# A change to a kernel

A Trainium2 kernel in raw Bass. Each change is traced through the code before it is run; then its result is given, and at the end why.

## The inputs

The reference program's inputs, by name, type and shape:

~~~text
x: float32 [128, 64, 1024]
itok_B_0_7: int32 [128]
itok_B_0_23: int32 [128]
itok_B_3_7: int32 [128]
itok_B_78_3631: int32 [128]
L0_cond_W: float32 [1024, 1024]
L0_cond_Wr: float32 [8, 1024]
L0_cond_A: float32 [8, 16, 1024]
L0_cond_B: float32 [8, 1024, 16]
L1_cond_W: float32 [1024, 1024]
L1_cond_b: float32 [1024]
L1_cond_lora_As: float32 [32, 1024, 16]
L1_cond_lora_Bs: float32 [32, 16, 1024]
L2_cond_weight: float32 [8, 1024, 1024]
L3_cond_log_dt: float32 [64]
L3_cond_C: float32 [64, 64, 2]
L3_cond_log_A_real: float32 [64, 64]
L3_cond_A_imag: float32 [64, 64]
L3_cond_D: float32 [64]
~~~

## The kernel

This version passes the check below. Parts that the changes do not touch are left out, as marked.

~~~python
from contextlib import ExitStack
import concourse.bass as bass
from concourse import mybir
ALU = mybir.AluOpType
ACT = mybir.ActivationFunctionType
AX = mybir.AxisListType
F32 = mybir.dt.float32
F32R = mybir.dt.float32r
I32 = mybir.dt.int32
U32 = mybir.dt.uint32
BF16 = mybir.dt.bfloat16
P = 128
BATCHES, STEPS, D = 128, 64, 1024
KB = D // P
EXPERTS0, RANK = 8, 16
ADAPTERS = 32
ER = EXPERTS0 * RANK
EXPERTS2 = 8
TOK = 512
TILES = BATCHES * STEPS // TOK
TB = TOK // STEPS
SUB = TOK // P
# ... lines 23 to 29 stand in the diff
PLACES = 2 * SLOTS
T_READ, T_WRITE, T_PAR, T_RANK, T_FREE = 0, 144, 288, 360, 432
T_EXPERT, T_COUNT, T_SLOTS = 440, 448, 449
T_WIDTH = 450
FULL = BATCHES // 2
NS = 64
QN, RN = 32, 32
# ... lines 37 to 44 left out
def both(nc, name, shape, ctx):
    return (ctx.enter_context(nc.sbuf_tensor(name + "_hi", shape, F32R)),
            ctx.enter_context(nc.sbuf_tensor(name + "_lo", shape, F32R)))
# ... lines 48 to 52 left out
def scope(nc):
    ctx = ExitStack()
    def sb(name, shape, dt=F32):
        return ctx.enter_context(nc.sbuf_tensor(name, shape, dt))
    def ps(name, shape):
        return ctx.enter_context(nc.psum_tensor(name, shape, F32))
    def sem(name):
        return ctx.enter_context(nc.semaphore(name))
    return ctx, sb, ps, sem
TABLES = 15
def products_phase(nc, keep, across, io):
    ctx, sb, ps, sem = scope(nc)
    QW = D + ADAPTERS * RANK
    NCH = QW // HALF
    with ctx:
        s_parts = [both(nc, f"s{i}", [P, KB, P], ctx) for i in range(2)]
        pa = sb("pa", [P, ADAPTERS, KB + 1, RANK])
        prod = sb("prod", [P, 2, D])
        q_hi, q_lo = both(nc, "q", [P, KB, QW], ctx)
        q_raw = raw_under(nc, "q_raw", [P, KB, QW])
        s_raw = [sb(f"s_raw{i}", [P, KB, P]) for i in range(2)]
        ones = sb("ones", [P, P])
        before = sb("before", [P, P])
# ... lines 76 to 81 stand in the diff
        lang_i = sb("lang_i", [P, BATCHES], I32)
        lang = sb("lang", [P, BATCHES])
        langs = sb("langs", [P, STEPS])
# ... lines 85 to 131 left out
        consts_ready = sem("consts_ready")
# ... lines 133 to 140 left out
        with nc.Block() as block:
            @block.sync
            def _(sp):
# ... lines 144 to 148 left out
                for j in range(KB):
                    sp.dma_start(q_raw[:, j, 0:D], io["w1t"][j]).then_inc(q_loaded[j], 16)
                    sp.dma_start(q_raw[:, j, D:QW], io["a1"][j]).then_inc(q_loaded[j], 16)
                    if j == 1:
                        load_s(1, 1)
                halves = [(0, NS), (NS, 2 * NS)]
                for lo, hi in halves:
                    sp.dma_start(lar[lo:hi, :], io["log_a"]).then_inc(tables_loaded, 16)
                    sp.dma_start(aim[lo:hi, :], io["a_imag"]).then_inc(tables_loaded, 16)
                    sp.dma_start(cre[lo:hi, :], io["c"][0]).then_inc(tables_loaded, 16)
                    sp.dma_start(cim[lo:hi, :], io["c"][1]).then_inc(tables_loaded, 16)
                sp.dma_start(ldt[:], io["log_dt"].to_broadcast([P, STEPS])).then_inc(tables_loaded, 16)
                sp.dma_start(lang_i[:], io["lang"].to_broadcast([P, BATCHES])).then_inc(tables_loaded, 16)
# ... lines 162 to 172 left out
                for c in range(XC):
                    sp.dma_start(across["x0_raw"][:, c * XK:(c + 1) * XK, :],
                                 io["xt"][0, :, c * XK:(c + 1) * XK, :]).then_inc(across["x_loaded"][c], 16)
                for rows, blocks in ((KB, slice(0, KB)), (KB + 1, slice(KB, KB + 1))):
                    sp.wait_ge(a_copied, 2 + rows)
                    sp.dma_start(io["pa"].rearrange("s p (k r) -> p s k r", r=RANK)[:, :, blocks, :],
# ... lines 179 to 181 left out
            def _(pool):
                n = [0]
                def step(ins):
                    n[0] += 1
                    ins.then_inc(pool_step, 1)
                    pool.wait_ge(pool_step, n[0])
                ident = keep["ident"]
                step(pool.memset(ones[:], 1.0))
                step(pool.affine_select(out=keep["ident"][:], in_=ones[:], pattern=[[-1, P]], base=0,
                                        channel_multiplier=1, compare_op=ALU.is_equal, fill=0.0))
# ... lines 192 to 209 left out
                step(pool.iota(iota_f[:], [[1, 144]], base=0, channel_multiplier=0,
                          allow_small_or_imprecise_dtypes=True))
                step(pool.iota(iota_p[:], [[0, 1]], base=0, channel_multiplier=1,
                          allow_small_or_imprecise_dtypes=True))
                step(pool.iota(keep["iota8"][:], [[1, 8]], base=0, channel_multiplier=0,
                          allow_small_or_imprecise_dtypes=True))
                step(pool.iota(keep["lq"][:, 0, :], [[1, 32]], base=0, channel_multiplier=0,
                          allow_small_or_imprecise_dtypes=True))
                step(pool.iota(keep["lq"][:, 1, :], [[RN, 32]], base=0, channel_multiplier=0,
                          allow_small_or_imprecise_dtypes=True))
                step(pool.affine_select(out=keep["anti"][:], in_=ones[:], pattern=[[1, P]], base=1 - P,
                                   channel_multiplier=1, compare_op=ALU.is_equal, fill=0.0))
                step(pool.affine_select(out=before[:], in_=ones[:], pattern=[[1, P]], base=0,
                                   channel_multiplier=-1, compare_op=ALU.is_gt, fill=0.0))
# ... lines 224 to 235 stand in the diff
            @block.scalar
            def _(act):
                def split_s(m, par, last=False):
                    if last:
# ... lines 240 to 243 left out
                    act.copy(s_parts[par][0][:], s_raw[par][:]).then_inc(s_hi_ready, 1)
                def take_m(m, par, n):
                    act.wait_ge(block_done, m + 2)
                    act.wait_ge(m_stored[par], 16 * n)
                    act.copy(prod[:, par, :], p_g[par][:, 0:D]).then_inc(m_copied, 1)
# ... lines 249 to 251 left out
                act.sem_inc(m_copied, 2)
                act.sem_inc(m_stored[0], 16)
                act.sem_inc(m_stored[1], 16)
                act.wait_ge(s_diag, 1)
                act.copy(s_parts[0][0][:], s_raw[0][:]).then_inc(s_hi_ready, 1)
                for j in range(KB):
                    act.wait_ge(q_diag, j + 1)
                    act.copy(q_hi[:, j, :], q_raw[:, j, :]).then_inc(q_hi_ready, 1)
                for m in range(KB):
                    split_s(m + 1, (m + 1) % 2, last=(m == KB - 1))
                    take_m(m, m % 2, m // 2 + 1)
                    if m == 0:
                        act.wait_ge(tables_loaded, 16 * TABLES)
                        act.wait_ge(consts_ready, 1)
# ... lines 266 to 276 left out
            def _(dve):
                def rest_s(m, par):
                    dve.wait_ge(s_hi_ready, m + 1)
                    dve.tensor_tensor(s_parts[par][1][:], s_raw[par][:], s_parts[par][0][:], ALU.subtract
                                      ).then_inc(s_ready, 1)
                def take_a(m, par):
                    dve.wait_ge(block_done, m + 2)
                    dst = pa[:, :, bass.ds(m, 1), :].rearrange("p s a r -> p s (a r)")
                    dve.tensor_copy(dst, p_g[par][:, D:QW].rearrange("p (s r) -> p s r", r=RANK)
                                    ).then_inc(a_copied, 1)
                counts = {}
                def step(ins, signal=dve_step):
                    counts[signal] = counts.get(signal, 0) + 1
                    ins.then_inc(signal, 1)
                    dve.wait_ge(signal, counts[signal])
# ... lines 292 to 397 left out
                def state_coefficients():
# ... lines 399 to 416 left out
                    step(dve.tensor_tensor(co[:, CI, :], co[:, CI, :], sk[:, T2, :], ALU.subtract))
# ... lines 418 to 420 left out
                dve.sem_inc(a_copied, 2)
                dve.sem_inc(s_ready, 2)
                rest_s(0, 0)
                for j in range(KB):
                    dve.wait_ge(q_hi_ready, j + 1)
                    dve.tensor_tensor(q_lo[:, j, :], q_raw[:, j, :], q_hi[:, j, :], ALU.subtract
                                      ).then_inc(q_ready, 1)
                for m in range(KB):
                    rest_s(m + 1, (m + 1) % 2)
                    take_a(m, m % 2)
                    if m == 0:
                        dve.wait_ge(tables_loaded, 16 * TABLES)
                        dve.wait_ge(consts_ready, 1)
# ... lines 434 to 437 left out
            def _(pe):
                def product(m, par, first=False):
# ... lines 440 to 442 left out
                    hi, lo = s_parts[par]
                    for j in range(KB):
                        if first:
                            pe.wait_ge(q_ready, j + 1)
                        for w, q, start, stop in ((hi, q_hi, j == 0, False), (hi, q_lo, False, False),
                                                  (lo, q_hi, False, j == KB - 1)):
                            for n in range(NCH):
                                last = pe.matmul(p_g[par][:, n * HALF:(n + 1) * HALF], w[:, j, :],
                                                 q[:, j, n * HALF:(n + 1) * HALF], start=start, stop=stop)
                    last.then_inc(block_done, 1)
                pe.sem_inc(block_done, 1)
                product(0, 0, first=True)
# ... lines 455 to 467 left out
def layers01_phase(nc, keep, across, io):
    ctx, sb, ps, sem = scope(nc)
    with ctx:
        x_parts = [(sb("x0_hi", [P, KB, TOK], F32R), across["x0_lo"])]
        m_hi, m_lo = both(nc, "m01", [P, KB + 1, D], ctx)
        m_raw = raw_under(nc, "m01_raw", [P, KB + 1, D])
        x_parts.append(both(nc, "x1", [P, KB, TOK], ctx))
        x_raw = [across["x0_raw"], raw_under(nc, "x1_raw", [P, KB, TOK])]
# ... lines 476 to 490 stand in the diff
        topi = sb("topi", [P, SUB, 8], U32)
        topf = sb("topf", [P, SUB, 2])
        wt = sb("wt", [P, 5, SUB])
        turns = sb("turns", [P, 3, HT, QN])
        decay = sb("decay", [P, 2, HT, QN])
        whole = scratch[:, 0:3 * HT * QN].rearrange("p (i h q) -> p i h q", i=3, h=HT)
        acoef = turns[:, 1]
        kout = decay[0:QN, 0]
        p_out = [ps(f"p_out{i}", [P, TOK]) for i in range(4)]
        p_tok = [ps(f"p_tok{i}", [P, TOK]) for i in range(2)]
        p_h1 = ps("p_h1", [P, TOK])
        p_gt = ps("p_gt", [P, TOK])
        fixed_loaded = sem("fixed_loaded")
# ... lines 504 to 514 left out
        pa_hi_ready = sem("pa_hi_ready")
        pa_ready = sem("pa_ready")
        b_hi_ready = sem("b_hi_ready")
        b_ready = sem("b_ready")
        ranks_done = sem("ranks_done")
        out_done = sem("out_done")
# ... lines 521 to 523 left out
        lo_copied = sem("lo_copied")
        tok_taken = sem("tok_taken")
# ... lines 526 to 530 left out
        h1_product = sem("h1_product")
        h1_hi_ready = sem("h1_hi_ready")
        g_ready = sem("g_ready")
        h1_ready = sem("h1_ready")
# ... lines 535 to 542 left out
        k_step = sem("k_step")
        k_parts = sem("k_parts")
        k_copied = sem("k_copied")
        dve_passed = sem("dve_passed")
# ... lines 547 to 554 stand in the diff
        def raw_chunk(par, c):
            return x_raw[par][:, c * XK:(c + 1) * XK, :]
        with nc.Block() as block:
            @block.sync
            def _(sp):
                def adapters_of(t):
                    return [sp.value_load(adapter[0:1, bass.ds(t * TB + b, 1)], min_val=0,
# ... lines 562 to 574 stand in the diff
                                     ).then_inc(b_loaded, 16)
                def load_x(t, par):
                    sp.wait_ge(out_done, t * KB)
                    for c in range(XC):
                        sp.dma_start(raw_chunk(par, c),
# ... lines 580 to 586 stand in the diff
                    sp.dma_start(first_pa_raw[b // 4][:, b % 4, :],
                                 io["pa"][bass.ds(slots[b], 1)].rearrange("a p c -> p (a c)")).then_inc(pa_loaded, 16)
                sp.wait_ge(across["m_stored"][0], 16 * 6)
# ... lines 590 to 601 stand in the diff
                    ahead(2 * i + 2, 0)
                ahead(TILES - 1, 1)
                sp.wait_ge(out_done, TILES * KB)
                first = sp.value_load(keep["tbl"][0:1, T_EXPERT:T_EXPERT + 1], min_val=0, max_val=EXPERTS2 - 1)
                for k in range(KB):
                    sp.dma_start(across["w2_raw"][:, k, :], io["w2t"][bass.ds(first, 1), k].rearrange("a p c -> p (a c)")
# ... lines 608 to 641 stand in the diff
                        "h (q r) -> q h r", q=QN), kout).then_inc(k_stored, 16)
                    pool.wait_ge(k_stored, 16 * (t + 1))
                    pool.sem_inc(k_free, 1)
                pool.sem_inc(k_free, 1)
                split_pa(0, first=True)
# ... lines 647 to 653 left out
            def _(act):
                def x_hi(t, par, chunks):
                    for c in chunks:
                        act.wait_ge(x_loaded[c], t * 16 + 16)
                        act.copy(x_chunk(par, 0, c), raw_chunk(par, c)).then_inc(x_hi_ready, 1)
                def m_hi_parts(blocks):
                    for n in blocks:
                        act.wait_ge(m_loaded[n], 16)
                        act.copy(m_hi[:, n, :], m_raw[:, n, :]).then_inc(m_hi_ready, 1)
                def gates(t, first=False):
# ... lines 664 to 670 stand in the diff
                    act.activation(wt[:, 1, :], wt[:, 0, :], ACT.Exp, bias=keep["zero"][:]).then_inc(exp_ready, 1)
                def take(t, o):
                    act.wait_ge(out_done, t * KB + o + KB + 1)
                    act.wait_ge(out_stored[o % 2], t * (KB // 2) * 16 + (o // 2 + 1) * 16)
                    act.activation(x2_out[:, o % 2, :], p_out[o % 4][:], ACT.Identity,
                                   bias=keep["b1"][:, o:o + 1]).then_inc(out_copied, 1)
                    act.wait_ge(out_copied, t * KB + o + 5)
                    act.dma_start(io["x2"][bass.ds(t * TB, TB), :, o, :].rearrange("b p n -> p b n"),
                                  x2_out[:, o % 2, :].rearrange("p (b n) -> p b n", b=TB)
                                  ).then_inc(out_stored[o % 2], 16)
                def waves(t):
                    act.wait_ge(k_phases, t + 1)
                    act.activation(turns[:], turns[:], ACT.Sin, bias=keep["zero"][:], scale=TWO_PI).then_inc(k_waves, 1)
# ... lines 684 to 691 stand in the diff
                        if o == 3:
                            waves(t)
                act.sem_inc(out_copied, 4)
                act.sem_inc(out_stored[0], 16)
                act.sem_inc(out_stored[1], 16)
                x_hi(0, 0, range(XC))
                act.wait_ge(fixed_loaded, 32)
                act.copy(fixed[:, :, 0], fixed_raw).then_inc(fixed_hi_ready, 1)
                gates(0, first=True)
# ... lines 701 to 705 left out
                tile(TILES - 1, 1, ahead=False)
# ... lines 707 to 709 left out
            def _(dve):
                def x_lo(t, par):
                    for c in range(XC):
                        dve.wait_ge(x_hi_ready, t * XC + c + 1)
                        dve.tensor_tensor(x_chunk(par, 1, c), raw_chunk(par, c), x_chunk(par, 0, c),
                                          ALU.subtract).then_inc(x_ready, 1)
                def m_lo_parts(blocks):
                    for n in blocks:
                        dve.wait_ge(m_hi_ready, n + 1)
                        dve.tensor_tensor(m_lo[:, n, :], m_raw[:, n, :], m_hi[:, n, :], ALU.subtract
                                          ).then_inc(m_ready, 1)
                def take_tokens(t, first=False):
# ... lines 722 to 732 stand in the diff
                GATE_STEPS = 10 + 2 * SUB
                def gates(t):
                    n = [0]
                    def step(ins, signal=None):
                        if signal is not None:
                            ins.then_inc(signal, 1)
                            dve.wait_ge(signal, t + 1)
                        else:
                            n[0] += 1
                            ins.then_inc(dve_step, 1)
                            dve.wait_ge(dve_step, t * GATE_STEPS + n[0])
                    bias = keep["gate_bias"][:, bass.ds(t * SUB, SUB), :]
                    wide = [P, SUB, 8]
                    iota8 = keep["iota8"][:, None, :].to_broadcast(wide)
                    step(dve.tensor_tensor(lg[:, 1], ranks0[:, :, 0:8], bias, ALU.add))
                    for s in range(SUB):
                        dve.sem_inc(dve_passed, 1)
                        step(dve.max(top[:, s, :], lg[:, 1, s, :]))
                        dve.sem_inc(dve_passed, 1)
                        step(dve.max_index(topi[:, s, :], top[:, s, :], lg[:, 1, s, :]))
                    step(dve.tensor_tensor(wt[:, 0, :], top[:, :, 1], top[:, :, 0], ALU.subtract), gap_ready)
                    step(dve.tensor_copy(topf[:], topi[:, :, 0:2]))
                    step(dve.tensor_tensor(lg[:, 0], iota8, topf[:, :, 0:1].to_broadcast(wide), ALU.is_equal))
                    step(dve.tensor_tensor(lg[:, 1], iota8, topf[:, :, 1:2].to_broadcast(wide), ALU.is_equal))
# ... lines 757 to 760 left out
                    step(dve.tensor_tensor(lg[:, 0], lg[:, 0], wt[:, 3, :, None].to_broadcast(wide), ALU.mult))
                    step(dve.tensor_tensor(lg[:, 1], lg[:, 1], wt[:, 4, :, None].to_broadcast(wide), ALU.mult))
                    step(dve.tensor_tensor(lg[:, 2], lg[:, 0], lg[:, 1], ALU.add))
                    h0 = ranks0[:, :, 8:FW].rearrange("p s (e r) -> p s e r", r=RANK)
                    step(dve.scalar_tensor_tensor(h0, h0, 2.0, lg[:, 2, :, :, None].to_broadcast([P, SUB, 8, RANK]),
                                                  ALU.mult, ALU.mult), gexp_ready)
                    assert n[0] == GATE_STEPS, n[0]
                def parts(product, hi, lo, product_ready, hi_ready, ready, t):
                    product.then_inc(product_ready, 1)
                    dve.wait_ge(product_ready, t + 1)
                    dve.tensor_copy(hi, scratch).then_inc(hi_ready, 1)
                    dve.wait_ge(hi_ready, t + 1)
                    dve.tensor_tensor(lo, scratch, hi, ALU.subtract).then_inc(ready, 1)
                    dve.wait_ge(ready, t + 1)
                def gated(t, par):
                    dve.wait_ge(gates_turned, t + 1)
                    dve.tensor_copy(g_parts[par][0][:], p_gt[:]).then_inc(g_hi_ready, 1)
                    dve.wait_ge(g_hi_ready, t + 1)
                    dve.tensor_tensor(g_parts[par][1][:], p_gt[:], g_parts[par][0][:], ALU.subtract
                                      ).then_inc(g_ready, 1)
# ... lines 781 to 788 stand in the diff
                def k_angles(t):
                    co = keep["co"][:, :, bass.ds(t * HT, HT)]
                    dve.wait_ge(k_free, t + 1)
                    for i, which in enumerate((0, 1, 1)):
                        dve.tensor_tensor(turns[:, i], co[:, UF, :, None].to_broadcast(wide),
                                          keep["lq"][:, which, None, :].to_broadcast(wide), ALU.mult
                                          ).then_inc(k_step, 1)
                    for i in range(2):
                        dve.tensor_tensor(decay[:, i], co[:, DRE, :, None].to_broadcast(wide),
                                          keep["lq"][:, i, None, :].to_broadcast(wide), ALU.mult
# ... lines 799 to 804 left out
                    dve.tensor_scalar(whole, turns[:], ROUND, ROUND, ALU.add, ALU.subtract).then_inc(k_step, 1)
                    dve.wait_ge(k_step, t * K_STEPS + K_STEPS)
                    dve.tensor_tensor(turns[:], turns[:], whole, ALU.subtract).then_inc(k_phases, 1)
                def k_tables(t):
# ... lines 809 to 814 left out
                    for i, part in ((1, CR), (2, CI)):
                        dve.tensor_tensor(turns[:, i], turns[:, i], co[:, part, :, None].to_broadcast(wide),
# ... lines 817 to 819 left out
                def k_take(t):
                    dve.wait_ge(k_done, t + 1)
                    dve.tensor_copy(kout, p_gt[0:QN, 0:HT * RN].rearrange(
                        "q (h r) -> q h r", r=RN)).then_inc(k_copied, 1)
                    dve.wait_ge(k_copied, t + 1)
                    dve.tensor_tensor(kout[0:1, :, 0], kout[0:1, :, 0], keep["dskip"][:, bass.ds(t * HT, HT)],
# ... lines 826 to 831 stand in the diff
                    if ahead:
                        take_tokens(t + 1)
                        gates(t + 1)
                    k_tables(t)
                    if ahead:
# ... lines 837 to 842 stand in the diff
                dve.tensor_tensor(fixed[:, :, 1], fixed_raw, fixed[:, :, 0], ALU.subtract).then_inc(fixed_ready, 1)
                dve.wait_ge(zeros_ready, 1)
                take_tokens(0, first=True)
# ... lines 846 to 852 left out
                tile(TILES - 1, 1, ahead=False)
            @block.tensor
            def _(pe):
                def three(out, w_hi, w_lo, v_hi, v_lo, start=False, stop=False):
                    pe.matmul(out, w_hi, v_hi, start=start, stop=False)
                    pe.matmul(out, w_hi, v_lo, start=False, stop=False)
                    return pe.matmul(out, w_lo, v_hi, start=False, stop=stop)
                def first_products(t, par):
                    x_hi, x_lo = x_parts[par]
# ... lines 862 to 878 stand in the diff
                    pe.wait_ge(tok_taken, t * (2 * SUB) + (2 * SUB + 4))
                    for s in range(SUB):
                        pe.matmul(p_h1[:, s * P:(s + 1) * P], ranks1_by_token[:, s, :], keep["ident"][:],
                                  start=(s == 0), stop=False)
                def kernel_rows(t):
                    pe.wait_ge(k_coefs, t + 1)
                    pe.sem_inc(pe_passed, 1)
                    for h in range(HT):
                        last = pe.matmul(p_gt[0:QN, h * RN:(h + 1) * RN], acoef[:, h, :], turns[:, 0, h, :],
                                         start=True, stop=True)
                    last.then_inc(k_done, 1)
                def turn_gates(t):
                    pe.wait_ge(gexp_ready, t + 1)
                    for s in range(SUB):
                        last = pe.transpose(p_gt[:, s * P:(s + 1) * P], ranks0[:, s, 8:FW], keep["ident"][:])
# ... lines 894 to 901 stand in the diff
                        if ahead and o == 3:
                            first_products(t + 1, 1 - par)
                        if ahead and o == 4:
                            turn_ranks(t + 1)
                        if ahead and o == 5:
                            turn_gates(t + 1)
                        if ahead and o == 7:
# ... lines 909 to 911 left out
                        cols = slice(o * P, (o + 1) * P)
                        out = p_out[o % 4][:]
                        pe.wait_ge(out_copied, t * KB + o + 1)
# ... lines 915 to 926 stand in the diff
                first_products(0, 0)
                turn_ranks(0)
                turn_gates(0)
# ... lines 930 to 935 left out
                tile(TILES - 1, 1, ahead=False)
def layer2_phase(nc, keep, across, io):
    ctx, sb, ps, sem = scope(nc)
    with ctx:
        w_lo = sb("w2_lo", [P, 2, KB, D], F32R)
        w_hi = sb("w2_hi", [P, 2, KB, D], F32R)
        w_raw = sb("w2_raw", [P, 4, D])
        x_raw = sb("x2_raw", [P, 2, 2, KB, STEPS])
        x_parts = [both(nc, f"x2_{i}", [P, KB, P], ctx) for i in range(2)]
        x3_out = sb("x3_out", [P, 2, D])
        p_out = [ps(f"p_x3_{i}", [P, 2 * HALF]) for i in range(4)]
# ... lines 947 to 956 left out
        pool_passed = sem("pool_passed2")
# ... lines 958 to 965 left out
        with nc.Block() as block:
# ... lines 967 to 984 left out
            def _(pool):
                def expert(u, par):
# ... lines 987 to 996 left out
                    for k in range(KB):
                        pool.wait_ge(w_loaded[k % 4], u * 32 + (k // 4 - 1) * 16)
                        raw = w_raw[:, k % 4, :]
# ... lines 1000 to 1002 left out
                        pool.sem_inc(pool_passed, 1)
# ... lines 1004 to 1010 left out
                pool.sem_inc(w_chunk, 4)
# ... lines 1012 to 1023 left out
            def _(act):
                def x_hi(s, par, n):
                    act.wait_ge(x_loaded[par], n * 32)
                    act.wait_ge(slot_done, s)
                    act.copy(x_parts[par][0][:].rearrange("p k (b n) -> p b k n", b=2), x_raw[:, par]
                             ).then_inc(x_hi_ready, 1)
                def take(s, par, n):
# ... lines 1031 to 1034 left out
                    act.copy(x3_out[:, par, 0:HALF], p_out[par][:, 0:HALF]).then_inc(left_copied, 1)
# ... lines 1036 to 1040 left out
                act.sem_inc(left_copied, 4)
                for n in range(2):
                    act.sem_inc(stored[n], 32)
                for k in range(KB):
# ... lines 1045 to 1049 left out
                    act.copy(w_hi[:, 0, k, :], first_raw[k]).then_inc(first_hi, 1)
# ... lines 1051 to 1066 left out
            def _(dve):
                def x_lo(s, par):
                    dve.wait_ge(x_hi_ready, s + 1)
                    hi, lo = [part[:].rearrange("p k (b n) -> p b k n", b=2) for part in x_parts[par]]
                    dve.tensor_tensor(lo, x_raw[:, par], hi, ALU.subtract).then_inc(x_ready, 1)
                def take(s, par, n):
                    dve.wait_ge(slot_done, s + 2)
                    dve.wait_ge(stored[par], n * 32)
                    dve.tensor_copy(x3_out[:, par, HALF:D], p_out[par][:, HALF:D]).then_inc(right_copied, 1)
                dve.sem_inc(x_ready, 2)
                dve.sem_inc(right_copied, 4)
# ... lines 1078 to 1096 left out
            def _(pe):
                def slot(s, par):
# ... lines 1099 to 1103 left out
                    x_hi, x_lo = x_parts[par]
                    for n in range(2):
                        out = p_out[par][:, n * HALF:(n + 1) * HALF]
                        cols = slice(n * HALF, (n + 1) * HALF)
                        for k in range(KB):
                            if n == 0:
                                pe.wait_ge(w_chunk, rank * KB + (k + 5))
                            hi = w_hi[:, bass.ds(wpar, 1), k, cols].rearrange("p a c -> p (a c)")
                            lo = w_lo[:, bass.ds(wpar, 1), k, cols].rearrange("p a c -> p (a c)")
                            pe.matmul(out, x_hi[:, k, :], hi, start=(k == 0), stop=False)
                            pe.matmul(out, x_hi[:, k, :], lo, start=False, stop=False)
                            last = pe.matmul(out, x_lo[:, k, :], hi, start=False, stop=(k == KB - 1))
                    last.then_inc(slot_done, 1)
                pe.sem_inc(slot_done, 1)
# ... lines 1118 to 1124 left out
def layer3_phase(nc, keep, io):
    ctx, sb, ps, sem = scope(nc)
    with ctx:
# ... lines 1128 to 1144 left out
        pool_passed = sem("pool_passed3")
# ... lines 1146 to 1151 left out
        with nc.Block() as block:
# ... lines 1153 to 1167 left out
            def _(pool):
                pool.iota(iota_l[:], [[1, D]], base=0, channel_multiplier=0,
                          allow_small_or_imprecise_dtypes=True).then_inc(iota_ready, 1)
                pool.sem_inc(t_ready, 2)
                def split(h, par, n):
                    pool.wait_ge(t_loaded[par], 16 * n)
                    pool.wait_ge(y_done, h + 1)
                    pool.sem_inc(pool_passed, 1)
# ... lines 1176 to 1183 left out
            def _(act):
# ... lines 1185 to 1193 left out
                for n in range(2):
                    act.sem_inc(stored[n], 16)
# ... lines 1196 to 1207 left out
            def _(dve):
# ... lines 1209 to 1222 left out
                dve.sem_inc(u_ready, 2)
                dve.sem_inc(masked_ready, 2)
                dve.sem_inc(out_ready, 4)
# ... lines 1226 to 1240 left out
            def _(pe):
                def turn(h, par, x_slot, n):
                    pe.wait_ge(x_loaded[x_slot], 16 * n)
                    pe.wait_ge(u_ready, h + 1)
                    for k in range(KB):
                        last = pe.transpose(p_u[par][:, k * P:(k + 1) * P], x_raw[:, x_slot, k * P:(k + 1) * P],
                                            keep["ident"][:])
                    last.then_inc(turned, 1)
                def convolve(h, par):
# ... lines 1250 to 1254 left out
                    for k in range(KB):
                        for w, t in ((u_hi, t_hi), (u_hi, t_lo), (u_lo, t_hi)):
                            for bank in range(k * P // HALF, D // HALF):
                                lo, hi = max(k * P, bank * HALF), (bank + 1) * HALF
                                first = k == 0 and w is u_hi and t is t_hi
                                done = (k + 1) * P == hi if k >= KB // 2 else (bank == 0 and k == KB // 2 - 1)
                                last = pe.matmul(p_y[par][:, lo:hi], w[:, k, :], t[:, lo - k * P:hi - k * P],
                                                 start=first, stop=done and w is u_lo)
                    last.then_inc(y_done, 1)
                pe.sem_inc(y_done, 2)
# ... lines 1265 to 1274 left out
def bass_cond_resid(nc, io, phases=5):
    ctx = ExitStack()
    with ctx:
        def sb(name, shape, dt=F32):
            return ctx.enter_context(nc.sbuf_tensor(name, shape, dt))
        keep = {
# ... lines 1281 to 1287 stand in the diff
            "zero": sb("zero", [P, 1]),
            "adapter": sb("adapter", [1, BATCHES], I32),
            "tbl": sb("tbl", [1, T_WIDTH], I32),
# ... lines 1291 to 1295 left out
        across = {
            "a_stored": ctx.enter_context(nc.semaphore("a_stored")),
            "m_stored": [ctx.enter_context(nc.semaphore(f"m_stored{i}")) for i in range(2)],
            "x_loaded": [ctx.enter_context(nc.semaphore(f"x_loaded{i}")) for i in range(XC)],
            "w2_loaded": [ctx.enter_context(nc.semaphore(f"first_w2_loaded{k}")) for k in range(KB)],
            "w2_raw": nc.alloc_sbuf_tensor_at("first_w2_raw", [P, KB, D], F32, offset=nc.sbuf_base),
        }
        with nc.sbuf_tensor("x0_lo", [P, KB, TOK], F32R) as x0_lo:
            across["x0_lo"] = x0_lo
            across["x0_raw"] = raw_under(nc, "x0_raw", [P, KB, TOK])
# ... lines 1306 to 1312 left out
def kernel(**inputs):
# ... lines 1314 to 1317 left out
    arrays = {
        "xt": a["x"].reshape(TILES, TOK, KB, P).transpose(0, 3, 2, 1),
# ... lines 1320 to 1326 left out
        "fixed": np.concatenate([
            a["L0_cond_Wr"].reshape(EXPERTS0, KB, P).transpose(2, 1, 0),
            a["L0_cond_A"].reshape(ER, KB, P).transpose(2, 1, 0)], axis=2),
        "w1t": a["L1_cond_W"].T.reshape(KB, P, D),
        "b1": a["L1_cond_b"].reshape(KB, P).T,
        "a1": a["L1_cond_lora_As"].transpose(1, 0, 2).reshape(KB, P, ADAPTERS * RANK),
        "b1r": a["L1_cond_lora_Bs"],
        "w2t": a["L2_cond_weight"].transpose(0, 2, 1).reshape(EXPERTS2, KB, P, KB, P)[..., ::-1]
        .reshape(EXPERTS2, KB, P, D),
# ... lines 1336 to 1343 left out
    io = {name: nc.dram_tensor(name + "_dram", value.shape, mybir.dt.from_np(value.dtype), kind="ExternalInput").ap()
          for name, value in arrays.items()}
    io["out"] = nc.dram_tensor("out_dram", (BATCHES, STEPS, D), F32, kind="ExternalOutput").ap()
    for name, shape in (("m01", (KB + 1, P, D)), ("pa", (ADAPTERS, P, AW)), ("x2", (BATCHES, P, KB, STEPS)),
                        ("x3", (PLACES, STEPS, D)), ("kpad", (STEPS, KROW))):
        io[name] = nc.dram_tensor(name + "_dram", shape, F32, kind="Internal").ap()
    k = io["kpad"]
    io["toeplitz"] = bass.AP(tensor=k.tensor, offset=0, ap=[[KROW, STEPS], [1, P], [1, D]])
# ... lines 1352 to 1354 left out
~~~

## The check

Each version is built for the chip and then run in the instruction-level simulator with its race detector on. The run must end, and the outputs must be finite and agree with the reference within bounds. A version can fail by a data race, a semaphore race, a deadlock, NaN or inf, wrong values, a read of memory that it has not written, or a refusal by the build. The simulator fills memory that was never written with NaN and refuses most reads of bytes that still belong to an earlier tile. The race detector takes semaphore waits and drains, with what follows from them, as order. Queue order serves between TensorE's matmuls and transposes, except in the row-tile case below; on another engine it does not order a compute instruction's write after an earlier compute instruction's read, whatever the distance. It also counts as data races, when nothing orders them, two engines on one PSUM bank and 32-partition quadrant, reads included; two matmuls from different row tiles of one tiling mode into one bank and quadrant; and two Pool instructions in which different Q7 cores both read or both write the same 16 partitions, the cores being counted from each operand's start partition. A wait on an engine's compute instruction covers its earlier compute instructions. Most reads of SBUF or PSUM bytes last written under another tensor's name are refused, padding included.

## Change 1, to the kernel above

~~~diff
--- before.py
+++ after.py
@@ -23,7 +23,10 @@
 AW = (KB + 1) * RANK
 HALF = 512
 FW = EXPERTS0 + ER
-TW = FW + TB // 2 * RANK
+PW = 2 * RANK
+TW = FW + 2 * PW
+WIN = FW + PW
+HALF_TOK = TOK // 2
 XK = 2
 XC = KB // XK
 SLOTS = (BATCHES + EXPERTS2) // 2
@@ -76,6 +79,7 @@
         zrow = sb("zrow", [STEPS, P])
         iota_f = sb("iota_f", [P, 144])
         iota_p = sb("iota_p", [P, 1])
+        own_low = sb("own_low", [P, TB])
         tri = sb("tri", [P, 8, 8])
         eid_i = sb("eid_i", [P, 1], I32)
         eid = sb("eid", [P, 1])
@@ -224,12 +228,14 @@
                 step(pool.affine_select(out=tri[:], in_=ones[:, 0:64].rearrange("p (a b) -> p a b", a=8),
                                    pattern=[[1, 8], [-1, 8]], base=0, channel_multiplier=0,
                                    compare_op=ALU.is_ge, fill=0.0))
-                own = keep["own2"]
-                step(pool.memset(own[:], 2.0))
-                step(pool.affine_select(out=own[:], in_=own[:], pattern=[[-RANK, TB], [0, STEPS]], base=0,
-                                   channel_multiplier=1, compare_op=ALU.is_ge, fill=0.0))
-                pool.affine_select(out=own[:], in_=own[:], pattern=[[RANK, TB], [0, STEPS]], base=RANK,
-                                   channel_multiplier=-1, compare_op=ALU.is_gt, fill=0.0).then_inc(consts_ready, 1)
+                for first, own in ((0, own_low), (P // 2, keep["own2"])):
+                    step(pool.memset(own[:], 2.0))
+                    halves = own[:].rearrange("p (a b) -> p a b", a=2)
+                    step(pool.affine_select(out=halves, in_=halves, pattern=[[0, 2], [-RANK, TB // 2]], base=-first,
+                                            channel_multiplier=1, compare_op=ALU.is_ge, fill=0.0))
+                    step(pool.affine_select(out=halves, in_=halves, pattern=[[0, 2], [RANK, TB // 2]],
+                                            base=RANK + first, channel_multiplier=-1, compare_op=ALU.is_gt, fill=0.0))
+                pool.tensor_tensor(keep["own2"][:], keep["own2"][:], own_low[:], ALU.add).then_inc(consts_ready, 1)
                 with pool.Fori(1, 4) as i:
                     diag_s(2 * i, 0, i + 1)
                     diag_s(2 * i + 1, 1, i + 1)
@@ -476,15 +482,15 @@
         by_token = sb("by_token", [P, 2, KB, 2, TW], F32R)
         by_token_raw = raw_under(nc, "by_token_raw", [P, 2, KB, 2, TW])
         pa_raw = sb("pa_raw", [P, TB // 2, AW])
-        ba_hi, ba_lo = both(nc, "ba_tile", [P, TB * RANK], ctx)
+        ba_hi, ba_lo = both(nc, "ba_tile", [P, 2, P], ctx)
         w_raw = sb("w_raw", [P, D])
-        b_hi, b_lo = both(nc, "b1_tile", [P, D], ctx)
+        b_both = sb("b1_tile", [P, 2, D], F32R)
         g_parts = [both(nc, f"g{i}", [P, TOK], ctx) for i in range(2)]
         h1_hi, h1_lo = both(nc, "h1", [P, TOK], ctx)
         ranks0 = sb("ranks0", [P, SUB, FW])
         scratch = ranks0[:].rearrange("p s c -> p (s c)")[:, 0:TOK]
         ranks1_by_token = sb("ranks1_by_token", [P, SUB, P])
-        with_lo = sb("with_lo", [P, TW])
+        with_lo = sb("with_lo", [P, WIN])
         x2_out = sb("x2_out", [P, 2, TOK])
         lg = sb("lg", [P, 3, SUB, 8])
         top = sb("top", [P, SUB, 8])
@@ -547,8 +553,8 @@
         pe_passed = sem("pe_passed")
         pool_passed = sem("pool_passed01")
         adapter = keep["adapter"]
-        fixed = by_token[:, :, :, :, 0:FW].rearrange("p a k h c -> p (a k) h c")
-        fixed_raw = by_token_raw[:, :, :, 1, 0:FW].rearrange("p a k c -> p (a k) c")
+        fixed = by_token[:, :, :, :, PW:PW + FW].rearrange("p a k h c -> p (a k) h c")
+        fixed_raw = by_token_raw[:, :, :, 1, PW:PW + FW].rearrange("p a k c -> p (a k) c")
         def x_chunk(par, part, c):
             return x_parts[par][part][:, c * XK:(c + 1) * XK, :]
         first_pa_raw = [pa_raw[:], w_raw[:, 0:TB // 2 * AW].rearrange("p (b c) -> p b c", c=AW)]
@@ -562,13 +568,13 @@
                                           max_val=ADAPTERS - 1) for b in range(TB)]
                 def load_pa(t, slots):
                     for half in range(2):
-                        sp.wait_ge(pa_ready, t * 4 + (2 * half + 2))
+                        sp.wait_ge(pa_ready, t * 6 + (3 * half + 3))
                         for b in range(TB // 2):
                             sp.dma_start(pa_raw[:, b, :],
                                          io["pa"][bass.ds(slots[half * TB // 2 + b], 1)].rearrange("a p c -> p (a c)")
                                          ).then_inc(pa_loaded, 16)
                 def load_b(t, slots):
-                    sp.wait_ge(b_ready, t + 1)
+                    sp.wait_ge(b_ready, t * 2 + 2)
                     for b in range(TB):
                         sp.dma_start(w_raw[b * RANK:(b + 1) * RANK, :],
                                      io["b1r"][bass.ds(slots[b], 1)].rearrange("a r c -> (a r) c")
@@ -580,7 +586,7 @@
                                      io["xt"][bass.ds(t, 1), :, c * XK:(c + 1) * XK, :].rearrange("a p k n -> p (a k) n")
                                      ).then_inc(x_loaded[c], 16)
                 for half in range(2):
-                    sp.dma_start(by_token_raw[:, half, :, 1, 0:FW], io["fixed"]).then_inc(fixed_loaded, 16)
+                    sp.dma_start(by_token_raw[:, half, :, 1, PW:PW + FW], io["fixed"]).then_inc(fixed_loaded, 16)
                 slots = adapters_of(0)
                 sp.wait_ge(across["a_stored"], 32)
                 for b in range(TB):
@@ -590,12 +596,12 @@
                 sp.wait_ge(across["m_stored"][1], 16 * 5)
                 for n in range(KB + 1):
                     sp.dma_start(m_raw[:, n, :], io["m01"][n]).then_inc(m_loaded[n], 16)
-                sp.wait_ge(pa_ready, 6)
+                sp.wait_ge(pa_ready, 9)
                 load_b(0, slots)
                 def ahead(t, par):
                     slots = adapters_of(t)
+                    load_x(t, par)
                     load_pa(t, slots)
-                    load_x(t, par)
                     load_b(t, slots)
                 with sp.Fori(0, TILES // 2 - 1) as i:
                     ahead(2 * i + 1, 1)
@@ -608,34 +614,38 @@
                                  ).then_inc(across["w2_loaded"][k], 16)
             @block.gpsimd
             def _(pool):
-                pool.sem_inc(pa_ready, 2)
-                pool.sem_inc(b_ready, 1)
+                pool.sem_inc(pa_ready, 3)
                 def split_pa(t, first=False):
                     for half in range(2):
                         batches = TB if first else TB // 2 * (half + 1)
                         pool.wait_ge(pa_loaded, t * (TB * 16) + 16 * batches)
                         pool.wait_ge(ranks_done, t + 1)
                         raw = (first_pa_raw[half] if first else pa_raw[:]).rearrange("p b (k r) -> p b k r", r=RANK)
-                        hi, lo = [by_token[:, half, :, part, FW:TW].rearrange("p k (b r) -> p b k r", r=RANK)
-                                  for part in range(2)]
-                        cols = slice(half * TB // 2 * RANK, (half + 1) * TB // 2 * RANK)
-                        last_hi, last_lo = [part[:, cols].rearrange("p (b r) -> p b r", r=RANK)
+                        pairs = [[by_token[:, half, :, part, cols:cols + PW].rearrange("p k (b r) -> p b k r", r=RANK)
+                                  for part in range(2)] for cols in (0, PW + FW)]
+                        of_pair = [raw[:, 2 * n:2 * n + 2, 0:KB, :] for n in range(2)]
+                        last_hi, last_lo = [part[:, half, :].rearrange("p (a b r) -> p a b r", a=2, r=RANK)
                                             for part in (ba_hi, ba_lo)]
+                        last_raw = raw[:, None, :, KB, :].to_broadcast([P, 2, TB // 2, RANK])
                         pool.sem_inc(pool_passed, 1)
-                        pool.tensor_scalar(hi, raw[:, :, 0:KB, :], 1.0, 0.0, ALU.mult, ALU.add
-                                           ).then_inc(pa_hi_ready, 1)
-                        pool.tensor_scalar(last_hi, raw[:, :, KB, :], 1.0, 0.0, ALU.mult, ALU.add
-                                           ).then_inc(pa_hi_ready, 1)
-                        pool.wait_ge(pa_hi_ready, t * 4 + (2 * half + 2))
-                        pool.tensor_tensor(lo, raw[:, :, 0:KB, :], hi, ALU.subtract).then_inc(pa_ready, 1)
-                        pool.tensor_tensor(last_lo, raw[:, :, KB, :], last_hi, ALU.subtract).then_inc(pa_ready, 1)
+                        for n in range(2):
+                            pool.tensor_scalar(pairs[n][0], of_pair[n], 1.0, 0.0, ALU.mult, ALU.add
+                                               ).then_inc(pa_hi_ready, 1)
+                        pool.tensor_scalar(last_hi, last_raw, 1.0, 0.0, ALU.mult, ALU.add).then_inc(pa_hi_ready, 1)
+                        pool.wait_ge(pa_hi_ready, t * 6 + (3 * half + 3))
+                        for n in range(2):
+                            pool.tensor_tensor(pairs[n][1], of_pair[n], pairs[n][0], ALU.subtract).then_inc(pa_ready, 1)
+                        pool.tensor_tensor(last_lo, last_raw, last_hi, ALU.subtract).then_inc(pa_ready, 1)
                 def split_b(t):
                     pool.wait_ge(b_loaded, 16 * TB * (t + 1))
                     pool.wait_ge(out_done, t * KB + KB)
                     pool.sem_inc(pool_passed, 1)
-                    pool.tensor_scalar(b_hi[:], w_raw[:], 1.0, 0.0, ALU.mult, ALU.add).then_inc(b_hi_ready, 1)
-                    pool.wait_ge(b_hi_ready, t + 1)
-                    pool.tensor_tensor(b_lo[:], w_raw[:], b_hi[:], ALU.subtract).then_inc(b_ready, 1)
+                    for half in range(2):
+                        rows = slice(half * P // 2, (half + 1) * P // 2)
+                        pool.tensor_scalar(b_both[rows, half, :], w_raw[rows, :], 1.0, 0.0, ALU.mult, ALU.add
+                                           ).then_inc(b_hi_ready, 1)
+                        pool.wait_ge(b_hi_ready, t * 2 + half + 1)
+                        pool.sem_inc(pool_passed, 1)
                 def store_k(t):
                     pool.wait_ge(k_ready, t + 1)
                     pool.dma_start(io["kpad"][bass.ds(t * HT, HT), P - 1:P - 1 + D].rearrange(
@@ -664,7 +674,7 @@
                     for s in range(SUB):
                         act.wait_ge(tok_done, t * SUB + s + 1)
                         act.wait_ge(tok_taken, t * (2 * SUB) + (2 * s + 4))
-                        act.copy(with_lo[:], p_tok[s % 2][:, TW:2 * TW]).then_inc(lo_copied, 1)
+                        act.copy(with_lo[:], p_tok[s % 2][:, WIN:2 * WIN]).then_inc(lo_copied, 1)
                         if first:
                             m_hi_parts(range(2 * s, 2 * s + 2))
                     act.wait_ge(gap_ready, t + 1)
@@ -684,8 +694,8 @@
                     act.activation(decay[:], decay[:], ACT.Exp, bias=keep["zero"][:]).then_inc(k_waves, 1)
                 def tile(t, par, ahead=True):
                     for o in range(KB):
-                        if ahead and o < 2:
-                            x_hi(t + 1, 1 - par, range(o * XC // 2, (o + 1) * XC // 2))
+                        if ahead and o == 0:
+                            x_hi(t + 1, 1 - par, range(XC))
                         if ahead and o == 3:
                             gates(t + 1)
                         take(t, o)
@@ -722,11 +732,14 @@
                     for s in range(SUB):
                         dve.wait_ge(lo_copied, t * SUB + s + 1)
                         bank = p_tok[s % 2]
-                        half = s * 2 // SUB
-                        dve.tensor_tensor(ranks0[:, s, :], bank[:, 0:FW], with_lo[:, 0:FW], ALU.add
+                        known, pair = (slice(PW, WIN), slice(0, PW)) if s % 2 == 0 else (slice(0, FW), slice(FW, WIN))
+                        dve.tensor_tensor(ranks0[:, s, :], bank[:, known], with_lo[:, known], ALU.add
                                           ).then_inc(tok_taken, 1)
-                        dve.tensor_tensor(ranks1_by_token[:, s, half * 64:(half + 1) * 64], bank[:, FW:TW],
-                                          with_lo[:, FW:TW], ALU.add).then_inc(tok_taken, 1)
+                        twice = ranks1_by_token[:, s, :].rearrange("p (a c) -> p a c", a=2)
+                        dve.tensor_tensor(twice[:, :, s % 2 * PW:(s % 2 + 1) * PW],
+                                          bank[:, None, pair].to_broadcast([P, 2, PW]),
+                                          with_lo[:, None, pair].to_broadcast([P, 2, PW]), ALU.add
+                                          ).then_inc(tok_taken, 1)
                         if first:
                             m_lo_parts(range(2 * s, 2 * s + 2))
                     dve.wait_ge(tok_taken, t * (2 * SUB) + 2 * SUB + 4)
@@ -781,8 +794,16 @@
                 def ranks1(t):
                     dve.wait_ge(ranks_done, t + 2)
                     dve.wait_ge(out_done, t * KB + KB)
-                    parts(dve.tensor_tensor(scratch, p_h1[:], keep["own2"][:].rearrange("p b n -> p (b n)"),
-                                            ALU.mult), h1_hi[:], h1_lo[:], h1_product, h1_hi_ready, h1_ready, t)
+                    parts(dve.tensor_tensor(scratch.rearrange("p (b n) -> p b n", b=TB),
+                                            p_h1[:].rearrange("p (b n) -> p b n", b=TB),
+                                            keep["own2"][:, :, None].to_broadcast([P, TB, STEPS]), ALU.mult), h1_hi[:], h1_lo[:], h1_product, h1_hi_ready, h1_ready, t)
+                def b_lo(t):
+                    for half in range(2):
+                        rows = slice(half * P // 2, (half + 1) * P // 2)
+                        others = slice((1 - half) * P // 2, (2 - half) * P // 2)
+                        dve.wait_ge(b_hi_ready, t * 2 + half + 1)
+                        dve.tensor_tensor(b_both[others, half, :], w_raw[rows, :], b_both[rows, half, :], ALU.subtract
+                                          ).then_inc(b_ready, 1)
                 DRE, UF, CR, CI = range(4)
                 K_STEPS = 9
                 wide = [P, HT, QN]
@@ -826,6 +847,7 @@
                                       ALU.add).then_inc(k_ready, 1)
                 def tile(t, par, ahead=True):
                     ranks1(t)
+                    b_lo(t)
                     k_angles(t)
                     if ahead:
                         x_lo(t + 1, 1 - par)
@@ -837,6 +859,7 @@
                         gated(t + 1, 1 - par)
                     k_take(t)
                 dve.sem_inc(tok_taken, 4)
+                dve.sem_inc(b_ready, 2)
                 dve.memset(ranks1_by_token[:], 0.0).then_inc(zeros_ready, 1)
                 x_lo(0, 0)
                 dve.wait_ge(fixed_hi_ready, 1)
@@ -862,17 +885,17 @@
                     pe.wait_ge(x_ready, t * XC + XC)
                     for s in range(SUB):
                         tokens = slice(s * P, (s + 1) * P)
-                        both_parts = by_token[:, s * 2 // SUB].rearrange("p k h c -> p k (h c)")
+                        window = by_token[:, s * 2 // SUB, :, :, s % 2 * PW:s % 2 * PW + WIN]
                         if s % 2 == 0:
-                            pe.wait_ge(pa_ready, t * 4 + (s + 4))
+                            pe.wait_ge(pa_ready, t * 6 + (s * 3 // 2 + 6))
                         pe.wait_ge(tok_taken, t * (2 * SUB) + 2 * s + 2)
                         for k in range(KB):
                             def with_hi():
-                                return pe.matmul(p_tok[s % 2][:, 0:2 * TW], x_hi[:, k, tokens], both_parts[:, k, :],
+                                return pe.matmul(p_tok[s % 2][:, 0:2 * WIN], x_hi[:, k, tokens], window[:, k],
                                                  start=(k == 0), stop=(k == KB - 1))
                             if k < KB - 1:
                                 with_hi()
-                            pe.matmul(p_tok[s % 2][:, 0:TW], x_lo[:, k, tokens], both_parts[:, k, 0:TW],
+                            pe.matmul(p_tok[s % 2][:, 0:WIN], x_lo[:, k, tokens], window[:, k, 0],
                                       start=False, stop=False)
                         with_hi().then_inc(tok_done, 1)
                 def turn_ranks(t):
@@ -894,8 +917,23 @@
                     last.then_inc(gates_turned, 1)
                 def last_ranks(t, par):
                     pe.wait_ge(g_ready, t + 1)
-                    three(p_h1[:], ba_hi[:], ba_lo[:], g_parts[par][0][:], g_parts[par][1][:],
-                          stop=True).then_inc(ranks_done, 1)
+                    for half in range(2):
+                        tokens = slice(half * HALF_TOK, (half + 1) * HALF_TOK)
+                        last = three(p_h1[:, tokens], ba_hi[:, half, :], ba_lo[:, half, :],
+                                     g_parts[par][0][:, tokens], g_parts[par][1][:, tokens], stop=(half == 1))
+                    last.then_inc(ranks_done, 1)
+                def add_ranks(t, par, o):
+                    cols = slice(o * P, (o + 1) * P)
+                    three(p_out[o % 4][:], m_hi[:, KB, cols], m_lo[:, KB, cols], g_parts[par][0][:], g_parts[par][1][:])
+                    if o == 0:
+                        pe.wait_ge(h1_ready, t + 1)
+                        pe.wait_ge(b_ready, t * 2 + 4)
+                    for half in range(2):
+                        tokens = slice(half * HALF_TOK, (half + 1) * HALF_TOK)
+                        for part in (h1_hi, h1_lo):
+                            last = pe.matmul(p_out[o % 4][:, tokens], b_both[:, half, cols], part[:, tokens],
+                                             start=False, stop=(half == 1 and part is h1_lo))
+                    last.then_inc(out_done, 1)
                 def tile(t, par, ahead=True):
                     x_hi, x_lo = x_parts[par]
                     for o in range(KB):
@@ -915,12 +953,10 @@
                         for k in range(KB):
                             three(out, m_hi[:, k, cols], m_lo[:, k, cols], x_hi[:, k, :], x_lo[:, k, :],
                                   start=(k == 0))
-                        three(out, m_hi[:, KB, cols], m_lo[:, KB, cols], g_parts[par][0][:], g_parts[par][1][:])
-                        if o == 0:
-                            pe.wait_ge(h1_ready, t + 1)
-                            pe.wait_ge(b_ready, t + 2)
-                        three(out, b_hi[:, cols], b_lo[:, cols], h1_hi[:], h1_lo[:], stop=True
-                              ).then_inc(out_done, 1)
+                        if o == 1:
+                            add_ranks(t, par, 0)
+                        if o > 0:
+                            add_ranks(t, par, o)
                 pe.sem_inc(out_done, KB)
                 pe.sem_inc(ranks_done, 1)
                 pe.wait_ge(fixed_ready, 1)
@@ -1281,7 +1317,7 @@
             "ident": sb("ident", [P, P]),
             "anti": sb("anti", [P, P]),
             "iota8": sb("iota8", [P, 8]),
-            "own2": sb("own2", [P, TB, STEPS], BF16),
+            "own2": sb("own2", [P, TB]),
             "gate_bias": sb("gate_bias", [P, STEPS, 8], BF16),
             "b1": sb("b1", [P, KB]),
             "length": sb("length", [P, 1]),
~~~

### Trace

1. Inventory, in the diff's order.
   - Constants: PW=32, FW=136, TW=200 (unchanged value), WIN=168, HALF_TOK=256.
   - Products phase: new `own_low` [P,8]; Pool rebuilds the `own2` mask.
   - `ba_tile` becomes [P,2,128], `b_both` [P,2,D] replaces two tiles, and `with_lo` is 168 wide.
   - `fixed` moves to columns 32:168.
   - SP: `pa_ready` and `b_ready` counts change, and `load_x` goes before `load_pa`.
   - Pool: `split_pa` gives six increments a tile; `split_b` writes only hi, by halves.
   - ACT: reads `p_tok` at WIN and takes all x chunks at o==0.
   - DVE: `take_tokens` duplicates ranks, `ranks1` broadcasts the mask, and `b_lo` is new.
   - PE: windowed first products, halved `last_ranks`, and `add_ranks` with o=0 deferred to o=1.
   - `own2` becomes F32 [P,8].

2. Mask. For `first`=0 the selects keep p-16b>=0 and 16b+16-p>0, so `own_low` is 2 on rows 16b..16b+15, b=0..3, in both column halves. For `first`=64 `own2` takes rows 64+16b..64+16b+15. The sum is 2 on both row sets. Every select is wrapped in `step`, which waits, so the final add reads finished data. DVE waits `consts_ready` in the products phase. `own_low` is memset under its own name.

3. Space. `ba` grows by 2·512=1024 B, `with_lo` loses 128 B, `own2` goes from 1024 to 32 B, and `b_both` keeps 8192 B. Layers01 net is -96 B. Products net is -960 B.

4. Windows. For even s, columns 0:168 hold pair 0 then fixed; for odd s, 32:200 hold fixed then pair 1. DVE's `known, pair` is (32:168, 0:32) for even s and (0:136, 136:168) for odd s, which matches. s=3 gives half 1, pair 1, batches 6 and 7, and `of_pair[1]` of half 1 is `raw[:, 2:4]` of batches 4..7. The output is 336 columns, under 512. `x_lo` adds to columns 0:168 only, after `start` at k=0.

5. Is the rhs `window[:, k]`, [P,2,168] with outer step 200, legal beside a 336-column output? Partition is dim 0 and later steps (200, 1) stay in the row; the element counts agree at 336. An SBUF operand of start plus step/count pairs can carry that. Whether the builder also compares dimension lists is not printed; this remains the least settled operand.

6. Duplication and h1. `twice[:, :, s%2*32:...]` writes columns a·64+(s%2)·32, so rank rows after the turn are a·64+16b+r. `last_hi` has layout (a b r), the same rows. The remaining columns stay zero from the memset. With the mask, token batch a·4+b keeps rows 16b and 64+16b. `b_both[:, 0]` has hi of `w_raw[0:64]` on rows 0:64 and its lo on 64:128; half 1 is mirrored. The contraction gives (hi+lo)·h1 for each of h1_hi and h1_lo. The algebra agrees.

7. PSUM flags. `turn_ranks` starts only at s==0, clearing the whole bank's bits; s=1..3 overwrite and set them. Both `last_ranks` halves then accumulate. The first 256 columns see no `stop`; the Trainium skill's PSUM page says `last_mm` acts as plain 0x0. In `convolve`, too, the stop flags go on only part of a bank. In `add_ranks`, p_out[0] stays open while p_out[1] starts: different banks.

8. `pa_ready`. The initial value is 3, plus 6 a tile. PE waits 6t+6 at s=0 and 6t+9 at s=2: t=0 gives 6 and 9, t=15 gives 96 and 99, each equal to 3+6t+3 and 3+6t+6. SP `load_pa(1)` waits 9, then 12. `load_b(0)` waits 9, which frees `w_raw` from its first adapter data. `pa_hi_ready` 6t+3half+3 matches three increments a half.

9. `b_ready`. DVE adds 2 at the start and 2 a tile. `load_b(t)` waits 2t+2, after `b_lo(t-1)`; PE waits 2t+4. At t=0: 2 and 4; at t=8: 18 and 20; at t=15: 32 and 34. Does the SP wait also cover Pool's reads of `w_raw`? DVE waits `b_hi_ready` 2t+1 and 2t+2 before its two increments, so Pool's reads are ordered through DVE. The same chain gives PE the hi rows.

10. Can `b_both` be overwritten under the previous tile's matmuls? Pool waits `out_done, t*KB + KB`, initial 8 plus 8 a tile, so tile t-1 is finished. DVE comes after Pool and also waited in `ranks1`. The halves written by Pool and DVE are disjoint.

11. Q7 cores. The half-1 `tensor_scalar` starts at partition 64, so its core 0 serves 64..79, which core 4 serves in `split_pa`. Is that pair unordered? Before half 1 Pool runs `pool.wait_ge(b_hi_ready, t * 2 + half + 1)` with half=0; that wait covers half 0 and all earlier Pool work. After half 1 it waits 2t+2, so following full-width instructions are ordered too. Half 0 uses cores 0..3 on 0..63, as full-width ones do. The GPSIMD page of the Trainium skill warns of just this lack of a barrier, and these waits supply it.

12. `b_lo` operands: both SBUF inputs start on the same partition (0 or 64), so no differing-quadrant input pair exists; only the output is shifted by 64. It reads no PSUM.

13. Deadlock. DVE now blocks in `b_lo(t)` on Pool's `split_b(t)`, needing `load_b(t)` (SP, 2t+2 satisfied by `b_lo(t-1)`) and tile t-1 done. PE finishes tile t-1 without anything DVE does after `b_lo(t)`. The Pool loop order is left out; `store_k(t-1)` needs `k_take(t-1)`, which precedes `b_lo(t)`, and `split_pa(t+1)` needs `last_ranks(t)`, issued before tile t. SP `load_x(t+1)` first waits 8(t+1), tile t-1 done, which needs only loads issued earlier on SP. ACT's `x_hi` at o==0 waits only on those loads.

14. Deferred o=0. PE waits `h1_ready` in iteration o==1, before `turn_ranks(t+1)` overwrites p_h1 at o==4. `take(t,0)` waits 8t+9, posted by `add_ranks(0)`. PE needs that copy at o==4: `out_copied` 8t+5 with initial 4. The o=7 increment still follows every x and h1 read of the tile, so `load_x` is safe.

15. `fixed`: DMA, hi copy and lo subtract all use 32:168, and the pair columns are written by Pool as `by_token`. Each window byte is written under its own name before PE's `fixed_ready` and `pa_ready` waits pass.

16. Weighing: no fault was found. The riskiest new access is Pool's half-width write at partition 64, closed by the `b_hi_ready` waits after each half; the residual doubt is the multi-dimensional matmul operand of step 5. The forecast is a pass.

Verdict before the run: it passes the check (chance of passing: 82 in 100).

### Result

The version passed the check. It also gave the right result on a Trainium2 chip.

## Why change 1 passed

A near version failed with a data race:

~~~text
RaceCondition: Serialization hazard (Pool instruction with Q7 core 0 reading SBUF partitions 64-79 then Pool instruction with Q7 core 4 reading SBUF partitions 64-79): the earlier instruction is Pool instruction #60 and engine Pool is only synchronized with Pool instructions through #58 when the current instruction issues; two Q7 cores both reading, or both writing, the same 16 SBUF partitions at the same time can corrupt data and hang the Pool engine (seen on trn2 hardware). Make the Pool engine wait for the earlier instruction's completion before it issues the current one.
Earlier instruction:
[cut]
~~~

From that version to this one:

~~~diff
--- before.py
+++ after.py
@@ -645,4 +645,6 @@
                         pool.tensor_scalar(b_both[rows, half, :], w_raw[rows, :], 1.0, 0.0, ALU.mult, ALU.add
                                            ).then_inc(b_hi_ready, 1)
+                        pool.wait_ge(b_hi_ready, t * 2 + half + 1)
+                        pool.sem_inc(pool_passed, 1)
                 def store_k(t):
                     pool.wait_ge(k_ready, t + 1)
@@ -693,6 +695,6 @@
                 def tile(t, par, ahead=True):
                     for o in range(KB):
-                        if ahead and o < 2:
-                            x_hi(t + 1, 1 - par, range(o * XC // 2, (o + 1) * XC // 2))
+                        if ahead and o == 0:
+                            x_hi(t + 1, 1 - par, range(XC))
                         if ahead and o == 3:
                             gates(t + 1)
~~~

The easiest place to break is Pool's `split_b`. Its copies cover `b_both[rows, half, :]` and `w_raw[rows, :]`. With half 1 the operands start at partition 64, so core 0 serves partitions 64 to 79. In a full-width Pool instruction, such as those of `split_pa`, core 4 serves them.

The near version lacked `pool.wait_ge(b_hi_ready, t * 2 + half + 1)` in this loop. The other change in the diff, to ACT's `x_hi` chunks, touches no Pool instruction. Its message names exactly that pairing: core 0 reading 64-79, then core 4 reading 64-79, with Pool synchronized only through #58 while the earlier instruction is #60. Instruction #60 is likely the half-1 copy, and the later one likely a full-width instruction after it; the code of both is cut.

In the passing version half 1 waits for 2t+2, which the two increments a tile reach only when that copy has completed. The same wait with half 0 stands between the two copies. The rule about two cores on the same 16 partitions comes from the message, and the check states it too. The GPSIMD page of the Trainium skill adds that consecutive Pool instructions are no barrier between cores.

The shared buffer also holds. Apart from the initial 2, DVE adds to `b_ready` only after waiting on `b_hi_ready`, so the SP wait for 2t+2 covers Pool's and DVE's reads of `w_raw`.

The trace in hindsight. Step 11 decided it: it found core 0 and core 4 meeting on partitions 64 to 79 and closed the pair with the two waits, 2t+1 and 2t+2. The near version's message confirms the hazard. The pass settles the doubt of step 5: the build takes `window[:, k]` of shape [P, 2, 168] beside a 336-column output, and the chip run gave the right result with it. Step 13 rested partly on the Pool loop order, which is left out; the run ended without a deadlock, in line with its reading.

To carry over. When a Pool instruction is cut to rows that start at a partition other than 0, count its cores from that start, and check for a completion wait between it and the full-width Pool instructions before and after it that touch the same partitions.
